# A change to a kernel

A Trainium2 kernel in raw Bass for eight cores. Each change is traced through the code before it is run; then its result is given, and at the end why.

## The inputs

From the reference program:

~~~python
kernel_name = 'mk_recurrent_d1_jaxref_1024_4e6351'
~~~

The reference program's inputs, by name, type and shape, before any split over the cores:

~~~text
L0_attn_x: float32 [2, 8192, 1024]
L0_attn_Wq: float32 [1024, 1024]
L0_attn_bq: float32 [1024]
L0_attn_Wk: float32 [1024, 1024]
L0_attn_bk: float32 [1024]
L0_attn_Wv: float32 [1024, 1024]
L0_attn_bv: float32 [1024]
L0_attn_Wo: float32 [1024, 1024]
L0_attn_bo: float32 [1024]
L0_ffn_W_fc: float32 [4096, 1024]
L0_ffn_ln_w: float32 [4096]
L0_ffn_ln_b: float32 [4096]
L0_ffn_W_proj: float32 [1024, 4096]
~~~

## The kernel

This version passes the check below. Parts that the changes do not touch are left out, as marked.

~~~python
import numpy as np
from contextlib import ExitStack
import ml_dtypes
import concourse.bass as bass
import concourse.mybir as mybir
F32 = mybir.dt.float32
BF16 = mybir.dt.bfloat16
AF = mybir.ActivationFunctionType
ALU = mybir.AluOpType
AXX = mybir.AxisListType.X
D = 1024
HP = 8
FF = 4096
HCN = FF // 128
SEQ = 8192
NG = SEQ // 512
OWN = SEQ // 4
LAG = 4
LN_EPS = 1e-5
ABS_EPS = 1e-6
def build():
    nc = bass.Bass("TRN2", target_bir_lowering=False)
    def inp(name, shape, dt=F32):
        return nc.dram_tensor(name, shape, dt, kind="ExternalInput").ap()
    x_kv = inp("x_kv", [SEQ, D])
    Wq_p = inp("Wq_p", [D, D])
    Wk_p = inp("Wk_p", [D, D])
# ... lines 28 to 32 left out
    bo_r = inp("bo_r", [128, D])
    WfT = inp("WfT", [HCN, 128, D])
    WpT = inp("WpT", [HCN, 128, D])
    lnw_i = inp("lnw", [128, HCN])
    lnb_i = inp("lnb", [128, HCN])
    tabk = inp("tabk", [NG, 128, 4096], BF16)
    tabq = inp("tabq", [4, 128, 4096], BF16)
    ind_i = inp("ind", [128, 1024], BF16)
    mask_i = inp("mask", [128, 512], BF16)
    y = nc.dram_tensor("y", [OWN, D], F32, kind="ExternalOutput").ap()
    K_dram = nc.dram_tensor("K_dram", [HP, 128, SEQ], BF16).ap()
    V_dram = nc.dram_tensor("V_dram", [HP, 128, 64 * 192], BF16).ap()
    xn_dram = nc.dram_tensor("xn_dram", [4, 128, 4096], BF16).ap()
    z_dram = nc.dram_tensor("z_dram", [HCN, 128, OWN], F32).ap()
    wp_dram = nc.dram_tensor("wp_dram", [HCN, 128, D], BF16).ap()
    es = ExitStack()
    def sb(name, shape, dt=F32):
        return es.enter_context(nc.sbuf_tensor(name, shape, dt))
    S = nc.alloc_semaphore
# ... lines 52 to 58 left out
    bvc = sb("bvc", [128, 8])
    lnwc = sb("lnwc", [128, HCN])
    lnbc = sb("lnbc", [128, HCN])
    uacc = sb("uacc", [16, 4])
    udiag = sb("udiag", [16, 16])
# ... lines 64 to 66 left out
    thr = sb("thr", [128, 4])
    Q_sb = sb("Q_sb", [128, HP * OWN], BF16)
    psS = [es.enter_context(nc.psum_tensor(f"psS{i}", [128, 1024], F32)) for i in range(2)]
    pb = [es.enter_context(nc.psum_tensor(f"pb{i}", [128, 512], F32)) for i in range(4)]
    esA = ExitStack()
    sbA = lambda name, shape, dt=F32: esA.enter_context(nc.sbuf_tensor(name, shape, dt))
    ind_s = sbA("ind_s", [128, 1024], BF16)
    Wk_sb = sbA("Wk_sb", [128, 8 * D], BF16)
    Wv_sb = sbA("Wv_sb", [128, 8 * D], BF16)
    Wq_sb = sbA("Wq_sb", [128, 8 * D], BF16)
    xt = sbA("xt", [128, 4 * D])
    xnb = [sbA(f"xnb{i}", [128, D], BF16) for i in range(2)]
    xnT = [sbA(f"xnT{i}", [128, 8 * 512], BF16) for i in range(2)]
    xo = [sbA(f"xo{i}", [128, 8 * 512], BF16) for i in range(2)]
    tab = [sbA(f"tab{i}", [128, 4096], BF16) for i in range(2)]
    kab = [sbA(f"kab{i}", [128, 1024], BF16) for i in range(2)]
    pa = sbA("pa", [128, 1024], BF16)
    pbb = sbA("pbb", [128, 1024], BF16)
    kr = [sbA(f"kr{i}", [128, 1024], BF16) for i in range(2)]
    sq = [sbA(f"sq{i}", [128, 1024], BF16) for i in range(2)]
    Vst = [sbA(f"Vst{i}", [128, 8 * 4 * 192], BF16) for i in range(2)]
    gt = [sbA(f"gt{i}", [128, D]) for i in range(2)]
    gjunk = sbA("gjunk", [128, D], BF16)
    bst = sbA("bst", [128, 4 * 2 * 6])
    mv = [sbA(f"mv{i}", [128, 8]) for i in range(2)]
    lnv = sbA("lnv", [128, 4])
    rst = [sbA(f"rst{i}", [128, 4]) for i in range(2)]
    esA.close()
    esW = ExitStack()
    wfc = esW.enter_context(nc.sbuf_tensor("wfc", [128, HCN * D], BF16))
    acc1 = esW.enter_context(nc.sbuf_tensor("acc1", [128, D], F32))
    acc0 = esW.enter_context(nc.sbuf_tensor("acc0", [128, D], F32))
    esB = ExitStack()
    sbB = lambda name, shape, dt=F32: esB.enter_context(nc.sbuf_tensor(name, shape, dt))
    xn5 = sbB("xn5", [128, 4096], BF16)
    zst = [sbB(f"zst{i}", [128, 512]) for i in range(4)]
    wfb = [sbB(f"wfb{i}", [128, D]) for i in range(2)]
    ta = sbB("ta", [128, D], BF16)
    tb = sbB("tb", [128, D], BF16)
    wpo = [sbB(f"wpo{i}", [128, D], BF16) for i in range(2)]
    Ksb = sbB("Ksb", [128, SEQ], BF16)
    Vsb = sbB("Vsb", [128, 64 * 192], BF16)
    Pb = [sbB(f"Pb{i}", [128, 1024], BF16) for i in range(LAG + 1)]
    rs = sbB("rs", [128, 512])
    cx = sbB("cx", [128, 512])
    esB.close()
    esD = ExitStack()
    sbD = lambda name, shape, dt=F32: esD.enter_context(nc.sbuf_tensor(name, shape, dt))
    zb = [sbD(f"zb{i}", [128, D]) for i in range(3)]
    wo_sb = sbD("wo_sb", [128, 8 * D], BF16)
    bob = sbD("bob", [128, D])
    hT = [sbD(f"hT{i}", [128, HCN * 256], BF16) for i in range(2)]
    t1 = [sbD(f"t1{i}", [128, 512]) for i in range(2)]
    hsq = [sbD(f"hsq{i}", [128, D], BF16) for i in range(2)]
    hs = sbD("hs", [128, D])
    hs1 = sbD("hs1", [128, 256])
    hq1 = sbD("hq1", [128, 512])
    xf = [sbD(f"xf{i}", [128, D]) for i in range(2)]
    out = [sbD(f"out{i}", [128, D]) for i in range(2)]
    meanc = sbD("meanc", [128, 16])
    negmu = sbD("negmu", [128, 16])
    varc = sbD("varc", [128, 16])
    rstdc = sbD("rstdc", [128, 16])
    esD.close()
    esW.close()
    esW2 = ExitStack()
    wpp = esW2.enter_context(nc.sbuf_tensor("wpp", [128, HCN * D], BF16))
    esW2.close()
    s_const = S("const_by_gpsimd")
    q_const = S("q_const")
    q_wk = [S(f"q_wk{i}") for i in range(4)]
    q_wv = S("q_wv")
    q_wq = S("q_wq")
    q_x = [S(f"q_x{i}") for i in range(4)]
    s_bst = S("bn_stats_done")
    s_mv = S("mean_var_done")
    s_lnv = S("ln_of_var")
    s_rst = S("rstd_done")
    s_xn = S("x_normed")
    s_tr = S("x_transposed")
    s_xev = S("xnT_copied")
    s_xo = S("own_xnT_kept")
    q_xn = S("q_xn")
    q_tab = [S("q_tab0"), S("q_tab1")]
    s_k = S("qk_projected")
    s_kev = S("qk_copied")
    s_m = S("rope_products")
    s_rope = S("rotated")
    s_sq = S("squared")
    s_ind = S("norms_summed")
    s_uk = S("k_norms_maxed")
    s_uq = S("q_norms_maxed")
    q_ko = [S("q_ko0"), S("q_ko1")]
    s_v = S("v_projected")
    s_vev = S("v_copied")
    q_vo = [S("q_vo0"), S("q_vo1")]
    q_g = [S("q_g0"), S("q_g1")]
    s_gabs = S("gabs_summed")
    s_gd = S("gamma_dve")
    s_gp = S("gamma_pe")
    s_bd = S("bound_dve")
    s_bp = S("bound_pe")
    s_ba = S("bound_act")
    q_kv = [S(f"q_kv{i}") for i in range(4)]
    s_S = S("scores")
    s_ex = S("exps")
    s_mask = S("masked")
    s_pv = S("pv")
    s_ue = S("unit_copied")
    s_nr = S("unit_norm_steps")
    q_wf = [S("q_wf0"), S("q_wf1")]
    s_tn = S("ternary_steps")
    s_tern = S("ternary_done")
    q_wp = [S("q_wp0"), S("q_wp1")]
    q_xt = S("q_xt")
    s_f = S("fc_done")
    s_zc = S("fc_copied")
    q_z = [S(f"q_z{i}") for i in range(4)]
    q_w2 = S("q_w2")
    q_wo = S("q_wo")
    q_bo = S("q_bo")
    q_zb = [S(f"q_zb{i}") for i in range(3)]
    s_gelu = S("gelu_done")
    s_hsq = S("h_squared")
    s_ha = S("h_added")
    s_hqa = S("h2_summed")
    s_hr = S("h_sums_folded")
    s_cp = S("c_rows_pe")
    s_cc = S("c_rows_copied")
    s_st = S("h_stats_pe")
    s_sd = S("h_stats_dve")
    s_sa = S("h_stats_act")
    q_f = [S("q_f0"), S("q_f1")]
    s_pj = S("proj_done")
    s_t = S("t_steps")
    s_si = S("silu_done")
    s_wo = S("wo_done")
    s_o = S("out_steps")
    q_y = [S("q_y0"), S("q_y1")]
    KU = lambda g, p: 4 * g + 4 * (g // 4) + p
    QU = lambda s, p: 20 * s + 16 + p
    NU = 80
    NST = [16 * s + 16 for s in range(4)]
    UNITS = [(q, s) for q in range(8) for s in range(4)]
    G0 = [0]
    for q, s in UNITS:
        G0.append(G0[-1] + NST[s])
    NSTEP = G0[-1]
    STEPS = [(u, q, s, kc, max(0, kc // 4 - 4 * s)) for u, (q, s) in enumerate(UNITS) for kc in range(NST[s])]
    DIAG = [kc >= 16 * s for (u, q, s, kc, a) in STEPS]
    NDIAG = [0]
    for d in DIAG:
        NDIAG.append(NDIAG[-1] + d)
    FREE = [G for G in range(NSTEP) if not DIAG[G]]
    TILE_STEPS = [(j, i) for j in range(64) for i in range(3 if j < 32 else 6)]
    PREP = {(FREE[n] if n < 96 else FREE[96 + 3 * (n - 96)]): ji for n, ji in enumerate(TILE_STEPS)}
    FILL0, FILL1 = 64, 1184
    def slots(G):
        k = G - G0[STEPS[G][0]]
        return 0 if not FILL0 <= G < FILL1 else 6 if k == LAG else 1
    SLOTS = [slots(G) for G in range(NSTEP)]
    FILL = [8 * 4 * HCN * sum(SLOTS[:G]) // sum(SLOTS) for G in range(NSTEP + 1)]
    FDONE = [next(G for G in range(NSTEP) if FILL[G + 1] >= 8 * n + 8) for n in range(4 * HCN)]
    BLOCKS_AT = {G: [n for n in range(4 * HCN) if FDONE[n] == G] for G in set(FDONE)}
    FREE_AT = {G0[4 * q + 3] + 16 * r + 15: (q + 1, r) for q in range(7) for r in range(4)}
    tr_ps = [psS[0][:, 0:512].bitcast(BF16), psS[0][:, 512:1024].bitcast(BF16)]
    kA, kB = psS[1][:, 0:512], psS[1][:, 512:1024]
    v0, v1 = pb[0], pb[1]
    ku, qu = pb[2], pb[3]
    cA, cB = pb[0], pb[1]
    fps = [pb[2], pb[3]]
    cps = [psS[0][:, 0:512], psS[0][:, 512:1024]]
    stp, sqp = pb[0], pb[1][:, 0:512]
    wop = [psS[1][:, 0:512], psS[1][:, 512:1024]]
    def proj_over(e):
        e.wait_ge(s_ind, NU)
        e.wait_ge(s_vev, 8 * NG)
        e.wait_ge(s_xo, NG)
        e.wait_ge(s_gabs, 64)
        e.wait_ge(s_uk, 2 * NG)
        e.wait_ge(s_bd, 4)
        e.wait_ge(s_gd, 3)
        e.wait_ge(q_ko[0], 16 * 32)
        e.wait_ge(q_ko[1], 16 * 32)
        e.wait_ge(q_vo[0], 16 * 8)
        e.wait_ge(q_vo[1], 16 * 8)
        e.wait_ge(q_xn, 16 * 4)
    def attn_over(e):
        e.wait_ge(s_pv, NSTEP)
        e.wait_ge(s_nr, 12 * 32)
    def ffn1_over(e):
        e.wait_ge(s_f, 4 * HCN)
        e.wait_ge(s_zc, 4 * HCN)
        for i in range(4):
            e.wait_ge(q_z[i], 16 * HCN)
    def prep_over(e):
        e.wait_ge(s_tern, 64)
        e.wait_ge(q_wp[0], 16 * 16)
        e.wait_ge(q_wp[1], 16 * 16)
    def sync_program(e):
        def load_x(g, sub):
            if g:
                e.wait_ge(s_xn, 4 * (g - 1) + sub + 1)
            r0 = 512 * g + 128 * sub
            e.dma_start(out=xt[:, sub * D:(sub + 1) * D], in_=x_kv[r0:r0 + 128, :]).then_inc(q_x[sub], 16)
        def load_tab(t):
            s, r = divmod(t, 5)
            if t >= 2:
                e.wait_ge(s_rope, 4 * (t - 1))
            src = tabq[s] if r == 4 else tabk[4 * s + r]
            e.dma_start(out=tab[t % 2][:], in_=src).then_inc(q_tab[t % 2], 16)
        def store_k(g, p):
            n = 4 * g + p
            e.wait_ge(s_rope, KU(g, p) + 1)
            e.dma_start(out=K_dram.rearrange("(r f) p c -> f p r c", f=4)[p][:, :, g * 512:(g + 1) * 512],
                        in_=kr[n % 2][:].rearrange("p (r c) -> p r c", r=2)).then_inc(q_ko[n % 2], 16)
        for sub in range(4):
            load_x(0, sub)
        e.dma_start(out=bkc[:], in_=bk_c).then_inc(q_const, 16)
        e.dma_start(out=bqc[:], in_=bq_c).then_inc(q_const, 16)
        e.dma_start(out=ind_s[:], in_=ind_i).then_inc(q_const, 16)
        load_tab(0)
        for sub in range(4):
            load_x(1, sub)
        load_tab(1)
        e.dma_start(out=bvc[:], in_=bv_c).then_inc(q_const, 16)
        e.dma_start(out=lnwc[:], in_=lnw_i).then_inc(q_const, 16)
        e.dma_start(out=lnbc[:], in_=lnb_i).then_inc(q_const, 16)
        e.dma_start(out=masks[:], in_=mask_i).then_inc(q_const, 16)
        for g in range(NG):
            t = g + g // 4
            store_k(g, 0)
            if g + 2 < NG:
                load_x(g + 2, 0)
                load_x(g + 2, 1)
            store_k(g, 1)
            if g + 2 < NG:
                load_x(g + 2, 2)
                load_x(g + 2, 3)
            store_k(g, 2)
            store_k(g, 3)
            if t + 2 < 20:
                load_tab(t + 2)
            e.wait_ge(s_vev, 8 * (g + 1))
            e.dma_start(out=V_dram.rearrange("q p (c v) -> p q c v", v=192)[:, :, 4 * g:4 * g + 4, :],
                        in_=Vst[g % 2][:].rearrange("p (q c v) -> p q c v", q=8, c=4)).then_inc(q_vo[g % 2], 16)
            if g % 4 == 3 and t + 3 < 20:
                load_tab(t + 3)
        proj_over(e)
        def load_kv(q, r):
            e.dma_start(out=Ksb[:, 2048 * r:2048 * (r + 1)],
                        in_=K_dram[q, :, 2048 * r:2048 * (r + 1)]).then_inc(q_kv[r], 16)
            e.dma_start(out=Vsb[:, 16 * 192 * r:16 * 192 * (r + 1)],
                        in_=V_dram[q, :, 16 * 192 * r:16 * 192 * (r + 1)]).then_inc(q_kv[r], 16)
        for r in range(4):
            load_kv(0, r)
        e.dma_start(out=xn5[:], in_=xn_dram[0]).then_inc(q_xt, 16)
        for G in range(NSTEP):
            for n in BLOCKS_AT.get(G, []):
                tt, hc = divmod(n, HCN)
                e.wait_ge(s_zc, n + 1)
                e.dma_start(out=z_dram[hc, :, tt * 512:(tt + 1) * 512], in_=zst[n % 4][:]).then_inc(q_z[n % 4], 16)
                if hc == HCN - 1 and tt + 1 < 4:
                    e.wait_ge(s_f, n + 1)
                    e.dma_start(out=xn5[:], in_=xn_dram[tt + 1]).then_inc(q_xt, 16)
            if G in FREE_AT:
                e.wait_ge(s_pv, G + 1)
                load_kv(*FREE_AT[G])
        ffn1_over(e)
        prep_over(e)
        for i in range(8):
            e.dma_start(out=wpp[:].rearrange("p (c n) -> p c n", c=HCN)[:, 4 * i:4 * i + 4, :],
                        in_=wp_dram.rearrange("c p n -> p c n")[:, 4 * i:4 * i + 4, :]).then_inc(q_w2, 16)
        def load_xf(tc):
            if tc >= 2:
                e.wait_ge(s_o, 8 * (tc - 1))
            e.dma_start(out=xf[tc % 2][:], in_=x_kv[tc * 512:tc * 512 + 128, :]).then_inc(q_f[tc % 2], 16)
        attn_over(e)
        load_xf(0)
        load_xf(1)
        for tc in range(16):
            e.wait_ge(s_o, 8 * (tc + 1))
            e.dma_start(out=y[tc * 128:(tc + 1) * 128, :], in_=out[tc % 2][:]).then_inc(q_y[tc % 2], 16)
            if tc + 2 < 16:
                load_xf(tc + 2)
        e.wait_ge(q_y[0], 16 * 8)
        e.wait_ge(q_y[1], 16 * 8)
    def gpsimd_program(e):
        e.memset(identb[:], 0.0).then_inc(s_const, 1)
        e.wait_ge(s_const, 1)
        e.affine_select(out=identb[:], in_=identb[:], compare_op=ALU.not_equal, fill=1.0, base=0,
                        pattern=[[-1, 128]], channel_multiplier=1)
        e.memset(epscol[:], LN_EPS)
        e.memset(uacc[:], 0.0).then_inc(s_const, 1)
        wv = lambda w: w.rearrange("(c p) n -> p c n", p=128)
# ... lines 362 to 373 left out
        def load_g(j):
            if j >= 2:
                e.wait_ge(s_gabs, j - 1)
            src = WfT[j] if j < 32 else WpT[j - 32]
            e.dma_start(out=gt[j % 2][:], in_=src).then_inc(q_g[j % 2], 16)
        for g in range(NG):
            s, k = divmod(g, 4)
            e.wait_ge(s_xev, 4 * g + 1)
            if k == 0 and s >= 2:
                e.wait_ge(s_k, QU(s - 2, 3) + 1)
                e.wait_ge(q_xn, 16 * (s - 1))
            e.tensor_copy(out=xo[s % 2][:].rearrange("p (f t) -> p f t", f=8)[:, :, 128 * k:128 * (k + 1)],
                          in_=xnT[g % 2][:].rearrange("p (f t) -> p f t", f=8)[:, :, 0:128]).then_inc(s_xo, 1)
            if k == 3:
                e.wait_ge(s_xo, 4 * (s + 1))
                e.dma_start(out=xn_dram[s], in_=xo[s % 2][:]).then_inc(q_xn, 16)
            for j in range(4 * g, 4 * g + 4):
                load_g(j)
        proj_over(e)
        def load_w(j):
            src = WfT[j] if j < 32 else WpT[j - 32]
            e.dma_start(out=wfb[j % 2][:], in_=src).then_inc(q_wf[j % 2], 16)
        e.memset(acc1[:], 0.0)
        e.memset(acc0[:], 0.0).then_inc(s_const, 1)
        load_w(0)
        load_w(1)
        for j in range(64):
            e.wait_ge(s_tern, j + 1)
            if j >= 32:
                e.dma_start(out=wp_dram[j - 32], in_=wpo[j % 2][:]).then_inc(q_wp[j % 2], 16)
            if j + 2 < 64:
                load_w(j + 2)
        ffn1_over(e)
        prep_over(e)
        e.dma_start(out=wo_sb[:].rearrange("p (c n) -> p c n", c=8),
                    in_=Wo.rearrange("(c p) n -> p c n", p=128)).then_inc(q_wo, 16)
        e.dma_start(out=bob[:], in_=bo_r).then_inc(q_bo, 16)
        def load_z(k):
            b, i = divmod(k, 8)
            if k >= 3:
                e.wait_ge(s_gelu, k - 2)
            e.dma_start(out=zb[k % 3][:].rearrange("p (c t) -> p c t", c=4),
                        in_=z_dram.rearrange("c p t -> p c t")[:, 4 * i:4 * i + 4, 256 * b:256 * (b + 1)]
                        ).then_inc(q_zb[k % 3], 16)
        for k in range(3):
            load_z(k)
        for k in range(61):
            load_z(k + 3)
    def tensor_program(e):
        e.wait_ge(s_const, 2)
        def transpose_x(g, sub):
            w = 4 * g + sub
            e.wait_ge(s_xn, w + 1)
            if w >= 2:
                e.wait_ge(s_xev, w - 1)
            for fc in range(8):
                tr = e.transpose(tr_ps[w % 2][:, fc * 128:(fc + 1) * 128], xnb[w % 2][:, fc * 128:(fc + 1) * 128],
                                 identb[:])
            tr.then_inc(s_tr, 1)
        def project_k(g, p):
            u = KU(g, p)
            if p == 0:
                e.wait_ge(s_xev, 4 * (g + 1))
            if g == 0:
                e.wait_ge(q_wk[p], 16)
            if u:
                e.wait_ge(s_kev, 2 * (u - 1) if p == 0 and g % 4 == 0 else 2 * u)
            for ab, bank in ((0, kA), (1, kB)):
                for fc in range(8):
                    c = fc * D + 256 * p + 128 * ab
                    mm = e.matmul(bank, Wk_sb[:, c:c + 128], xnT[g % 2][:, fc * 512:(fc + 1) * 512],
                                  start=(fc == 0), stop=(fc == 7))
            mm.then_inc(s_k, 1)
        def project_q(s, p):
            u = QU(s, p)
            banks = (kA, kB) if p % 2 == 0 else (v0[:], v1[:])
            if p == 0:
                e.wait_ge(s_xo, 4 * (s + 1))
                e.wait_ge(q_wq, 16)
                e.wait_ge(s_kev, 2 * u)
            elif p == 1:
# ... lines 455 to 477 left out
        def norms(u, p, bank):
            e.wait_ge(s_sq, u + 1)
            e.matmul(bank[:], ind_s[:, 128 * p:128 * (p + 1)], sq[u % 2][:, 0:512], start=(p == 0), stop=False)
            e.matmul(bank[:], ind_s[:, 512 + 128 * p:512 + 128 * (p + 1)], sq[u % 2][:, 512:1024],
                     start=False, stop=(p == 3)).then_inc(s_ind, 1)
# ... lines 483 to 500 left out
            project_k(g, 2)
            norms(KU(g, 1), 1, ku)
            if more:
                transpose_x(g + 1, 2)
            project_v(g, 2)
            if more:
                transpose_x(g + 1, 3)
            project_k(g, 3)
            norms(KU(g, 2), 2, ku)
            project_v(g, 3)
            if g % 4 == 3:
                s = g // 4
                if s:
                    e.wait_ge(s_uq, 2 * s)
                project_q(s, 0)
                norms(KU(g, 3), 3, ku)
                project_q(s, 1)
                norms(QU(s, 0), 0, qu)
                project_q(s, 2)
                norms(QU(s, 1), 1, qu)
                project_q(s, 3)
                norms(QU(s, 2), 2, qu)
                norms(QU(s, 3), 3, qu)
        e.wait_ge(s_bd, 2)
        e.matmul(pb[2][:, 0:16], ones_f[0:16, :], udiag[:], start=True, stop=True).then_inc(s_bp, 1)
        e.wait_ge(s_gd, 1)
        e.matmul(pb[3][:, 0:2], ones_f[:], gs2[:], start=True, stop=True).then_inc(s_gp, 1)
        proj_over(e)
        def scores(G):
            u, q, s, kc, a = STEPS[G]
            if G >= 2:
                e.wait_ge(s_ex, G - 1)
            if kc % 16 == 0 and kc // 16 == s:
                e.wait_ge(q_kv[s], 32 * (q + 1))
            b = psS[G % 2]
            qc = q * OWN + s * 512
            e.matmul(b[:, 128 * a:512], Ksb[0:64, 128 * kc:128 * (kc + 1)], Q_sb[0:64, qc + 128 * a:qc + 512],
                     start=True, stop=True)
            e.matmul(b[:, 512 + 128 * a:1024], Ksb[64:128, 128 * kc:128 * (kc + 1)],
                     Q_sb[64:128, qc + 128 * a:qc + 512], start=True, stop=True,
                     tile_position=(64, 0)).then_inc(s_S, 1)
        def weigh(G):
            u, q, s, kc, a = STEPS[G]
            if DIAG[G]:
                e.wait_ge(s_mask, NDIAG[G + 1])
            else:
                e.wait_ge(s_ex, G + 1)
            first, last = kc == 0, kc == NST[s] - 1
            if first and u:
                e.wait_ge(s_ue, u)
            P = Pb[G % (LAG + 1)]
            e.matmul(cA[:, 128 * a:512], Vsb[:, 192 * kc:192 * kc + 128], P[:, 128 * a:512], start=first, stop=last)
            e.matmul(cB[:, 128 * a:512], Vsb[:, 192 * kc + 64:192 * kc + 192], P[:, 512 + 128 * a:1024],
                     start=first, stop=last).then_inc(s_pv, 1)
        def ffn_in(k):
            n, fc = divmod(k, 8)
            tt, hc = divmod(n, HCN)
            if fc == 0:
                if hc == 0:
                    e.wait_ge(q_xt, 16 * (tt + 1))
                if tt == 0:
                    e.wait_ge(s_tern, hc + 1)
                if n >= 2:
                    e.wait_ge(s_zc, n - 1)
            mm = e.matmul(fps[n % 2][:], wfc[:, hc * D + fc * 128:hc * D + (fc + 1) * 128],
                          xn5[:, fc * 512:(fc + 1) * 512], start=(fc == 0), stop=(fc == 7))
            if fc == 7:
                mm.then_inc(s_f, 1)
        for G in range(NSTEP + LAG):
            if G < NSTEP:
                scores(G)
                for k in range(FILL[G], FILL[G + 1]):
                    ffn_in(k)
            if G >= LAG:
# ... lines 575 to 577 left out
        for i, a in enumerate((acc1, acc1, acc0, acc0)):
            if i >= 2:
                e.wait_ge(s_cc, i - 1)
            e.matmul(cps[i % 2], ones_f[:], a[:, 512 * (i % 2):512 * (i % 2) + 512],
                     start=True, stop=True).then_inc(s_cp, 1)
        def out_proj(k):
            tc, half = divmod(k, 2)
# ... lines 585 to 590 left out
            for cc in range(8):
                mm = e.matmul(wop[half], Q_sb[:, cc * OWN + tc * 128:cc * OWN + (tc + 1) * 128],
                              wo_sb[:, cc * D + half * 512:cc * D + (half + 1) * 512],
                              start=(cc == 0), stop=(cc == 7))
            mm.then_inc(s_wo, 1)
        def ffn_out(k):
            tc, half = divmod(k, 2)
            b = tc // 2
            if k == 0:
                e.wait_ge(q_w2, 16 * 8)
                e.wait_ge(s_zc, 4 * HCN)
            if k >= 2:
                e.wait_ge(s_t, 2 * k - 3)
            for hc in range(HCN):
                if k % 4 == 0 and hc % 4 == 0:
                    if k == 0 and hc:
                        sum_squares(hc // 4 - 1)
                    e.wait_ge(s_gelu, 8 * b + hc // 4 + 1)
                c = hc * 256 + (tc % 2) * 128
                mm = e.matmul(fps[half][:], hT[b % 2][:, c:c + 128],
                              wpp[:, hc * D + half * 512:hc * D + (half + 1) * 512],
                              start=(hc == 0), stop=(hc == HCN - 1))
            mm.then_inc(s_pj, 1)
        def sum_squares(k):
            i = k % 8
            e.wait_ge(s_hsq, k + 1)
            if i == 0 and k:
                e.wait_ge(s_hr, 2 * (k // 8))
            e.matmul(sqp, ones_b[:], hsq[k % 2][:, 0:512], start=(i == 0), stop=False)
            e.matmul(sqp, ones_b[:], hsq[k % 2][:, 512:1024], start=False, stop=(i == 7)).then_inc(s_hqa, 1)
        def stats(b):
# ... lines 622 to 626 left out
            for t in range(2):
                c = 2 * b + t
                e.matmul(stp[:, c:c + 1], hs1[:, 128 * t:128 * (t + 1)], ones_f[:, 0:1], start=True, stop=True)
                e.matmul(stp[:, 16 + c:17 + c], hq1[:, 128 * t:128 * (t + 1)], ones_f[:, 0:1],
                         start=True, stop=False)
                mm = e.matmul(stp[:, 16 + c:17 + c], hq1[:, 256 + 128 * t:256 + 128 * (t + 1)], ones_f[:, 0:1],
                              start=False, stop=True)
            mm.then_inc(s_st, 1)
        out_proj(0)
# ... lines 636 to 648 left out
    def scalar_program(e):
        e.wait_ge(s_const, 2)
        def rstd(g):
            e.wait_ge(s_mv, 4 * (g + 1))
            if g:
                e.wait_ge(s_rst, g)
            if g >= 2:
                e.wait_ge(s_xn, 4 * (g - 1))
            e.activation(out=lnv[:], in_=mv[g % 2][:].rearrange("p (s k) -> p s k", k=2)[:, :, 1], func=AF.Ln,
                         bias=epscol[:]).then_inc(s_lnv, 1)
            e.wait_ge(s_lnv, g + 1)
            e.activation(out=rst[g % 2][:], in_=lnv[:], func=AF.Exp, scale=-0.5).then_inc(s_rst, 1)
        def copy_x(g, sub):
            w = 4 * g + sub
            e.wait_ge(s_tr, w + 1)
            if sub == 0 and g >= 2:
                e.wait_ge(s_xo, g - 1)
            e.copy(out=xnT[g % 2][:].rearrange("p (f t) -> p f t", f=8)[:, :, sub * 128:(sub + 1) * 128],
                   in_=tr_ps[w % 2].rearrange("p (f t) -> p f t", f=8)).then_inc(s_xev, 1)
        def copy_qk(u, p, banks, bias):
            e.wait_ge(s_k, u + 1)
            if u >= 2:
                e.wait_ge(s_m, u - 1)
            for ab in range(2):
                e.activation(out=kab[u % 2][:, 512 * ab:512 * (ab + 1)], in_=banks[ab], func=AF.Identity,
                             bias=bias[:, 2 * p + ab:2 * p + ab + 1]).then_inc(s_kev, 1)
        def copy_v(g, sub):
            v = 4 * g + sub
            e.wait_ge(s_v, v + 1)
            if sub == 0 and g >= 2:
                e.wait_ge(q_vo[g % 2], 16 * (g // 2))
            for half, bank in ((0, v0), (1, v1)):
                dst = Vst[g % 2][:].rearrange("p (q c k d) -> p q c k d", q=8, c=4, k=3)
                e.copy(out=dst[:, 4 * half:4 * half + 4, sub, 0:3:2, :],
                       in_=bank[:].rearrange("p (q k d) -> p q k d", q=4, k=2)).then_inc(s_vev, 1)
        def gabs(j):
            e.wait_ge(q_g[j % 2], 16 * (j // 2 + 1))
            if j:
                e.wait_ge(s_gabs, j)
            e.activation(out=gjunk[:], in_=gt[j % 2][:], func=AF.Abs, accum_out=gsum[:, j:j + 1]).then_inc(s_gabs, 1)
        rstd(0)
        for sub in range(4):
# ... lines 691 to 703 left out
            copy_v(g, 1)
            if more:
                copy_x(g + 1, 1)
            gabs(4 * g + 1)
            copy_qk(KU(g, 2), 2, (kA, kB), bkc)
            if more:
                copy_x(g + 1, 2)
            copy_v(g, 2)
            if more:
                copy_x(g + 1, 3)
            gabs(4 * g + 2)
            copy_qk(KU(g, 3), 3, (kA, kB), bkc)
            copy_v(g, 3)
            gabs(4 * g + 3)
            if g % 4 == 3:
                for p in range(4):
                    copy_qk(QU(g // 4, p), p, (kA, kB) if p % 2 == 0 else (v0[:], v1[:]), bqc)
        e.wait_ge(s_bd, 3)
        e.activation(out=bias8[:], in_=bias8[:], func=AF.Ln).then_inc(s_ba, 1)
        e.wait_ge(s_ba, 1)
        e.activation(out=bias8[:], in_=bias8[:], func=AF.Exp, scale=0.5).then_inc(s_ba, 1)
        proj_over(e)
        for G in range(NSTEP):
            u, q, s, kc, a = STEPS[G]
            e.wait_ge(s_S, G + 1)
            if G > LAG:
                e.wait_ge(s_pv, G - LAG)
            e.activation(out=Pb[G % (LAG + 1)][:].rearrange("p (h t) -> p h t", h=2)[:, :, 128 * a:512],
                         in_=psS[G % 2][:].rearrange("p (h t) -> p h t", h=2)[:, :, 128 * a:512],
                         func=AF.Exp, scale=0.125, bias=bias8[:, q:q + 1]).then_inc(s_ex, 1)
        def gelu(k):
            b, i = divmod(k, 8)
            h = hT[b % 2][:, 1024 * i:1024 * (i + 1)]
            e.wait_ge(q_zb[k % 3], 16 * (k // 3 + 1))
            if i == 0 and b >= 2:
                e.wait_ge(s_pj, 4 * (b - 1))
                e.wait_ge(s_ha, 8 * (b - 1))
            e.activation(out=h, in_=zb[k % 3][:], func=AF.Gelu).then_inc(s_gelu, 1)
            if k == 0:
                e.wait_ge(s_pv, NSTEP)
            if k >= 2:
                e.wait_ge(s_hqa, k - 1)
            e.wait_ge(s_gelu, k + 1)
            e.activation(out=hsq[k % 2][:], in_=h, func=AF.Square).then_inc(s_hsq, 1)
        def rstd_h(b):
            e.wait_ge(s_sd, 4 * (b + 1))
            e.activation(out=varc[:, 2 * b:2 * b + 2], in_=varc[:, 2 * b:2 * b + 2], func=AF.Ln,
                         bias=epscol[:]).then_inc(s_sa, 1)
            e.wait_ge(s_sa, 2 * b + 1)
            e.activation(out=rstdc[:, 2 * b:2 * b + 2], in_=varc[:, 2 * b:2 * b + 2], func=AF.Exp,
                         scale=-0.5).then_inc(s_sa, 1)
        def gate(k):
            tc, half = divmod(k, 2)
            e.wait_ge(s_t, 2 * k + 2)
            if half == 0 and tc >= 2:
                e.wait_ge(q_y[tc % 2], 16 * (tc // 2))
            e.activation(out=out[tc % 2][:, 512 * half:512 * (half + 1)], in_=t1[k % 2][:], func=AF.Tanh,
                         scale=0.5).then_inc(s_si, 1)
        for k in range(8):
            gelu(k)
        e.wait_ge(s_nr, 12 * 32)
        for b in range(8):
            more = b + 1 < 8
            if more:
                gelu(8 * b + 8)
                gelu(8 * b + 9)
            rstd_h(b)
            if more:
                gelu(8 * b + 10)
                gelu(8 * b + 11)
            gate(4 * b)
# ... lines 775 to 783 left out
    def vector_program(e):
# ... lines 785 to 801 left out
        def normalise(g, sub):
            w = 4 * g + sub
            e.wait_ge(s_rst, g + 1)
            if w >= 2:
                e.wait_ge(s_tr, w - 1)
            e.tensor_scalar(out=xnb[w % 2][:], in0=xt[:, sub * D:(sub + 1) * D], scalar1=mv[g % 2][:, 2 * sub:2 * sub + 1],
                            scalar2=rst[g % 2][:, sub:sub + 1], op0=ALU.subtract, op1=ALU.mult).then_inc(s_xn, 1)
# ... lines 809 to 828 left out
        def rotate_k(g, p):
            n = 4 * g + p
            if n >= 2:
                e.wait_ge(q_ko[n % 2], 16 * (n // 2))
            rotate(KU(g, p), p, g + g // 4, kr[n % 2][:].rearrange("p (k t) -> p k t", k=2))
        def rotate_q(s, p):
            rotate(QU(s, p), p, 5 * s + 4,
                   Q_sb[:].rearrange("p (k f t) -> p f k t", k=2, f=4)[:, p, :, s * 512:(s + 1) * 512])
        def max_k(g):
            e.wait_ge(s_ind, KU(g, 3) + 1)
            e.reduce_max(uacc[:, 2:3], ku[0:16, :], axis=AXX).then_inc(s_uk, 1)
            e.wait_ge(s_uk, 2 * g + 1)
            e.tensor_max(uacc[:, 0:1], uacc[:, 0:1], uacc[:, 2:3]).then_inc(s_uk, 1)
        def max_q(s):
            e.wait_ge(s_ind, QU(s, 3) + 1)
            e.reduce_max(uacc[:, 3:4], qu[0:16, :], axis=AXX).then_inc(s_uq, 1)
            e.wait_ge(s_uq, 2 * s + 1)
            e.tensor_max(uacc[:, 1:2], uacc[:, 1:2], uacc[:, 3:4]).then_inc(s_uq, 1)
# ... lines 847 to 856 left out
            if more:
                normalise(g + 1, 0)
                normalise(g + 1, 1)
            rotate_k(g, 1)
            if more:
                normalise(g + 1, 2)
                normalise(g + 1, 3)
            rotate_k(g, 2)
            rotate_k(g, 3)
            if g % 4 == 3:
                s = g // 4
                rotate_q(s, 0)
                max_k(g)
                for p in range(1, 4):
                    rotate_q(s, p)
                max_q(s)
        e.wait_ge(s_uk, 2 * NG)
        e.wait_ge(s_uq, 8)
        e.tensor_mul(uacc[:, 2:3], uacc[:, 0:1], uacc[:, 1:2]).then_inc(s_bd, 1)
        e.wait_ge(s_bd, 1)
        e.tensor_scalar_mul(udiag[:], identb[0:16, 0:16], uacc[:, 2:3]).then_inc(s_bd, 1)
        e.wait_ge(s_gabs, 64)
        e.reduce_sum(gs2[:], gsum[:].rearrange("p (w j) -> p w j", w=2), axis=AXX).then_inc(s_gd, 1)
        e.wait_ge(s_bp, 1)
        e.reduce_max(bias8[:], pb[2][:, 0:16].rearrange("p (q h) -> p q h", h=2), axis=AXX).then_inc(s_bd, 1)
        e.wait_ge(s_gp, 1)
        e.tensor_scalar(out=thr[:, 0:2], in0=pb[3][:, 0:2], scalar1=0.5 / (D * FF), scalar2=0.5 * ABS_EPS,
                        op0=ALU.mult, op1=ALU.add).then_inc(s_gd, 1)
        e.wait_ge(s_gd, 2)
        e.tensor_scalar_mul(thr[:, 2:4], thr[:, 0:2], -1.0).then_inc(s_gd, 1)
        e.wait_ge(s_ba, 2)
        e.tensor_scalar_mul(bias8[:], bias8[:], -0.125).then_inc(s_bd, 1)
        proj_over(e)
        def ternary(j, i):
            w, b = j // 32, j % 2
            hc = j % 32
            n = 2 * j if w == 0 else 64 + 5 * hc
            if i == 0:
                e.wait_ge(q_wf[b], 16 * (j // 2 + 1))
                if j:
                    e.wait_ge(s_tern, j)
                e.tensor_scalar(out=ta[:], in0=wfb[b][:], scalar1=thr[:, w:w + 1], scalar2=None,
                                op0=ALU.is_gt).then_inc(s_tn, 1)
            elif i == 1:
                e.tensor_scalar(out=tb[:], in0=wfb[b][:], scalar1=thr[:, 2 + w:3 + w], scalar2=None,
                                op0=ALU.is_lt).then_inc(s_tn, 1)
            elif i == 2 and w == 0:
                e.wait_ge(s_tn, n + 2)
                e.tensor_sub(wfc[:, hc * D:(hc + 1) * D], ta[:], tb[:]).then_inc(s_tern, 1)
            elif i == 2:
                e.wait_ge(s_tn, n + 2)
                e.tensor_sub(ta[:], ta[:], tb[:]).then_inc(s_tn, 1)
            elif i == 3:
                if hc == 0:
                    e.wait_ge(s_const, 4)
                if hc >= 2:
                    e.wait_ge(q_wp[b], 16 * (hc // 2))
                e.wait_ge(s_tn, n + 3)
                e.tensor_scalar_mul(wpo[b][:], ta[:], lnwc[:, hc:hc + 1]).then_inc(s_tn, 1)
            elif i == 4:
                e.wait_ge(s_tn, n + 3)
                e.scalar_tensor_tensor(out=acc0[:], in0=ta[:], scalar=lnbc[:, hc:hc + 1], in1=acc0[:],
                                       op0=ALU.mult, op1=ALU.add).then_inc(s_tn, 1)
            else:
                e.wait_ge(s_tn, n + 4)
                e.tensor_add(acc1[:], acc1[:], wpo[b][:]).then_inc(s_tern, 1)
        def unit_copy(u):
            e.wait_ge(s_pv, G0[u + 1])
            if u:
                e.wait_ge(s_nr, 12 * u)
            e.tensor_copy(out=rs[0:64, :], in_=cA[64:128, :])
            e.tensor_copy(out=rs[64:128, :], in_=cB[0:64, :])
            e.tensor_copy(out=cx[0:64, :], in_=cA[0:64, :])
            e.tensor_copy(out=cx[64:128, :], in_=cB[64:128, :]).then_inc(s_ue, 1)
        def unit_norm(u, i):
            q, s = UNITS[u]
            k, step = divmod(i, 3)
            c = slice(128 * k, 128 * (k + 1))
            qc = q * OWN + s * 512 + 128 * k
            if step == 0:
                e.wait_ge(s_ue, u + 1)
                e.reciprocal(out=rs[:, c], in_=rs[:, c]).then_inc(s_nr, 1)
            elif step == 1:
                e.wait_ge(s_nr, 12 * u + i)
                e.tensor_mul(cx[:, c], cx[:, c], rs[:, c]).then_inc(s_nr, 1)
            else:
                e.wait_ge(s_nr, 12 * u + i)
                e.tensor_scalar_add(Q_sb[:, qc:qc + 128], cx[:, c], bvc[:, q:q + 1]).then_inc(s_nr, 1)
        def ffn_copy(n):
            e.wait_ge(s_f, n + 1)
            if n >= 4:
                e.wait_ge(q_z[n % 4], 16 * (n // 4))
            e.tensor_copy(out=zst[n % 4][:], in_=fps[n % 2][:]).then_inc(s_zc, 1)
        for G in range(NSTEP):
            u, q, s, kc, a = STEPS[G]
            k = G - G0[u]
            for n in BLOCKS_AT.get(G, []):
                ffn_copy(n)
            if u and k == LAG - 1:
                unit_copy(u - 1)
            if DIAG[G]:
                e.wait_ge(s_ex, G + 1)
                P = Pb[G % (LAG + 1)][:].rearrange("p (h t) -> p h t", h=2)[:, :, 128 * a:128 * (a + 1)]
                i = kc % 4
                m = masks[:, 128 * i:128 * (i + 1)].rearrange("p (h t) -> p h t", h=1).broadcast_to([128, 2, 128])
                e.tensor_mul(P, P, m).then_inc(s_mask, 1)
            if u and LAG <= k < LAG + 12:
                unit_norm(u - 1, k - LAG)
            if G in PREP:
                ternary(*PREP[G])
        unit_copy(31)
        for i in range(12):
            unit_norm(31, i)
        for i, d in enumerate((acc1, acc1, acc0, acc0)):
            e.wait_ge(s_cp, i + 1)
            e.tensor_copy(out=d[:, 512 * (i % 2):512 * (i % 2) + 512], in_=cps[i % 2]).then_inc(s_cc, 1)
        e.wait_ge(q_bo, 16)
        def add_h(k):
            b, i = divmod(k, 8)
            h = hT[b % 2][:, 1024 * i:1024 * (i + 1)]
            e.wait_ge(s_gelu, k + 1)
            if i == 0:
                if b:
                    e.wait_ge(s_hr, 2 * b)
                e.tensor_copy(out=hs[:], in_=h).then_inc(s_ha, 1)
            else:
                e.wait_ge(s_ha, k)
                e.tensor_add(hs[:], hs[:], h).then_inc(s_ha, 1)
        def fold(b):
            e.wait_ge(s_ha, 8 * (b + 1))
            if b:
                e.wait_ge(s_st, b)
            e.reduce_sum(hs1[:], hs[:].rearrange("p (c t) -> p t c", c=4), axis=AXX).then_inc(s_hr, 1)
            e.wait_ge(s_hqa, 8 * (b + 1))
            e.tensor_copy(out=hq1[:], in_=sqp).then_inc(s_hr, 1)
        def h_stats(b):
            c = slice(2 * b, 2 * b + 2)
            e.wait_ge(s_st, b + 1)
            e.tensor_scalar_mul(meanc[:, c], stp[:, 2 * b:2 * b + 2], 1.0 / FF).then_inc(s_sd, 1)
            e.wait_ge(s_sd, 4 * b + 1)
            e.tensor_scalar_mul(negmu[:, c], meanc[:, c], -1.0).then_inc(s_sd, 1)
            e.tensor_mul(meanc[:, c], meanc[:, c], meanc[:, c]).then_inc(s_sd, 1)
            e.wait_ge(s_sd, 4 * b + 3)
            e.scalar_tensor_tensor(out=varc[:, c], in0=stp[:, 16 + 2 * b:18 + 2 * b], scalar=1.0 / (128 * FF),
                                   in1=meanc[:, c], op0=ALU.mult, op1=ALU.subtract).then_inc(s_sd, 1)
        def gate_in(k):
# ... lines 1003 to 1008 left out
            if k >= 2:
                e.wait_ge(s_o, 4 * (k - 1))
            e.scalar_tensor_tensor(out=t[:], in0=acc1[:, c], scalar=negmu[:, tc:tc + 1], in1=fps[half][:],
                                   op0=ALU.mult, op1=ALU.add).then_inc(s_t, 1)
            e.wait_ge(s_t, 2 * k + 1)
# ... lines 1014 to 1068 left out
BF = ml_dtypes.bfloat16
def kv_rows(m):
    rows = []
    for g in range(NG):
        for t in [m] + [i for i in range(4) if i != m]:
            rows.append(np.arange((4 * g + t) * 128, (4 * g + t + 1) * 128))
    return np.concatenate(rows)
def own_rows(m):
    return np.concatenate([np.arange((4 * g + m) * 128, (4 * g + m + 1) * 128) for g in range(NG)])
def eo_perm():
    i = np.arange(D // 2).reshape(4, 1, 128)
    return np.concatenate([2 * i, 2 * i + 1], axis=1).reshape(D)
def rope_tables(pos):
    i = np.arange(D // 2, dtype=np.float32)
    fc = np.power(np.float32(10000.0), -2.0 * i / np.float32(D)).astype(np.float32)
    n = len(pos) // 512
    ang = pos.astype(np.float32)[None, :] * fc[:, None]
    cs = np.stack([np.cos(ang), np.sin(ang)], axis=0).reshape(2, 4, 128, n, 512)
    return np.ascontiguousarray(cs.transpose(3, 2, 1, 0, 4)).reshape(n, 128, 4096).astype(BF)
def prep_core(inp, c):
# ... lines 1089 to 1102 left out
    return {
# ... lines 1104 to 1111 left out
        "bo_r": np.ascontiguousarray(np.broadcast_to(f("L0_attn_bo"), (128, D))),
        "WfT": np.ascontiguousarray(Wf.reshape(HCN, 128, 8, 128).transpose(0, 3, 2, 1)).reshape(HCN, 128, D),
        "WpT": np.ascontiguousarray(Wp.T).reshape(HCN, 128, D),
        "lnw": np.ascontiguousarray(f("L0_ffn_ln_w").reshape(HCN, 128).T),
        "lnb": np.ascontiguousarray(f("L0_ffn_ln_b").reshape(HCN, 128).T),
        "tabk": rope_tables(rows),
        "tabq": rope_tables(own_rows(m)),
# ... lines 1119 to 1121 left out
_CACHE = {}
def _get_nc():
    if "nc" not in _CACHE:
        _CACHE["nc"] = build()
    return _CACHE["nc"]
def kernel(**inputs):
    from concourse.bass_utils import run_bass_kernel_spmd
    nc = _get_nc()
    in_maps = [prep_core(inputs, c) for c in range(8)]
    res = run_bass_kernel_spmd(nc, in_maps, core_ids=list(range(8)))
    out = np.zeros((2, SEQ, D), np.float32)
    for c in range(8):
        b, m = divmod(c, 4)
        out[b][own_rows(m)] = res.results[c]["y"]
    return out
~~~

## The check

Each version is built for the chip and then run in the instruction-level simulator with its race detector on. The run must end, and the outputs must be finite and agree with the reference within bounds. A version can fail by a data race, a semaphore race, a deadlock, NaN or inf, wrong values, a read of memory that it has not written, or a refusal by the build. The simulator fills memory that was never written with NaN and refuses most reads of bytes that still belong to an earlier tile. The race detector takes semaphore waits and drains, with what follows from them, as order. Queue order serves between TensorE's matmuls and transposes, except in the row-tile case below; on another engine it does not order a compute instruction's write after an earlier compute instruction's read, whatever the distance. It also counts as data races, when nothing orders them, two engines on one PSUM bank and 32-partition quadrant, reads included; two matmuls from different row tiles of one tiling mode into one bank and quadrant; and two Pool instructions in which different Q7 cores both read or both write the same 16 partitions, the cores being counted from each operand's start partition. A wait on an engine's compute instruction covers its earlier compute instructions. Most reads of SBUF or PSUM bytes last written under another tensor's name are refused, padding included.

## Change 1, to the kernel above

~~~diff
--- before.py
+++ after.py
@@ -99,12 +99,12 @@
     esB = ExitStack()
     sbB = lambda name, shape, dt=F32: esB.enter_context(nc.sbuf_tensor(name, shape, dt))
     xn5 = sbB("xn5", [128, 4096], BF16)
-    zst = [sbB(f"zst{i}", [128, 512]) for i in range(4)]
+    zst = [sbB(f"zst{i}", [128, 512]) for i in range(2)]
     wfb = [sbB(f"wfb{i}", [128, D]) for i in range(2)]
     ta = sbB("ta", [128, D], BF16)
     tb = sbB("tb", [128, D], BF16)
     wpo = [sbB(f"wpo{i}", [128, D], BF16) for i in range(2)]
-    Ksb = sbB("Ksb", [128, SEQ], BF16)
+    Kz = [sbB(f"Kz{i}", [128, SEQ], BF16) for i in range(2)]
     Vsb = sbB("Vsb", [128, 64 * 192], BF16)
     Pb = [sbB(f"Pb{i}", [128, 1024], BF16) for i in range(LAG + 1)]
     rs = sbB("rs", [128, 512])
@@ -112,7 +112,7 @@
     esB.close()
     esD = ExitStack()
     sbD = lambda name, shape, dt=F32: esD.enter_context(nc.sbuf_tensor(name, shape, dt))
-    zb = [sbD(f"zb{i}", [128, D]) for i in range(3)]
+    zb = [sbD(f"zb{i}", [128, D]) for i in range(2)]
     wo_sb = sbD("wo_sb", [128, 8 * D], BF16)
     bob = sbD("bob", [128, D])
     hT = [sbD(f"hT{i}", [128, HCN * 256], BF16) for i in range(2)]
@@ -172,6 +172,7 @@
     s_ex = S("exps")
     s_mask = S("masked")
     s_pv = S("pv")
+    s_kz = S("key_zeros")
     s_ue = S("unit_copied")
     s_nr = S("unit_norm_steps")
     q_wf = [S("q_wf0"), S("q_wf1")]
@@ -181,11 +182,11 @@
     q_xt = S("q_xt")
     s_f = S("fc_done")
     s_zc = S("fc_copied")
-    q_z = [S(f"q_z{i}") for i in range(4)]
+    q_z = [S(f"q_z{i}") for i in range(2)]
     q_w2 = S("q_w2")
     q_wo = S("q_wo")
     q_bo = S("q_bo")
-    q_zb = [S(f"q_zb{i}") for i in range(3)]
+    q_zb = [S(f"q_zb{i}") for i in range(2)]
     s_gelu = S("gelu_done")
     s_hsq = S("h_squared")
     s_ha = S("h_added")
@@ -257,8 +258,8 @@
     def ffn1_over(e):
         e.wait_ge(s_f, 4 * HCN)
         e.wait_ge(s_zc, 4 * HCN)
-        for i in range(4):
-            e.wait_ge(q_z[i], 16 * HCN)
+        for i in range(2):
+            e.wait_ge(q_z[i], 16 * 4 * HCN // 2)
     def prep_over(e):
         e.wait_ge(s_tern, 64)
         e.wait_ge(q_wp[0], 16 * 16)
@@ -314,8 +315,9 @@
                 load_tab(t + 3)
         proj_over(e)
         def load_kv(q, r):
-            e.dma_start(out=Ksb[:, 2048 * r:2048 * (r + 1)],
-                        in_=K_dram[q, :, 2048 * r:2048 * (r + 1)]).then_inc(q_kv[r], 16)
+            for h in range(2):
+                e.dma_start(out=Kz[h][64 * h:64 * h + 64, 2048 * r:2048 * (r + 1)],
+                            in_=K_dram[q, 64 * h:64 * h + 64, 2048 * r:2048 * (r + 1)]).then_inc(q_kv[r], 16)
             e.dma_start(out=Vsb[:, 16 * 192 * r:16 * 192 * (r + 1)],
                         in_=V_dram[q, :, 16 * 192 * r:16 * 192 * (r + 1)]).then_inc(q_kv[r], 16)
         for r in range(4):
@@ -325,7 +327,7 @@
             for n in BLOCKS_AT.get(G, []):
                 tt, hc = divmod(n, HCN)
                 e.wait_ge(s_zc, n + 1)
-                e.dma_start(out=z_dram[hc, :, tt * 512:(tt + 1) * 512], in_=zst[n % 4][:]).then_inc(q_z[n % 4], 16)
+                e.dma_start(out=z_dram[hc, :, tt * 512:(tt + 1) * 512], in_=zst[n % 2][:]).then_inc(q_z[n % 2], 16)
                 if hc == HCN - 1 and tt + 1 < 4:
                     e.wait_ge(s_f, n + 1)
                     e.dma_start(out=xn5[:], in_=xn_dram[tt + 1]).then_inc(q_xt, 16)
@@ -410,15 +412,13 @@
         e.dma_start(out=bob[:], in_=bo_r).then_inc(q_bo, 16)
         def load_z(k):
             b, i = divmod(k, 8)
-            if k >= 3:
-                e.wait_ge(s_gelu, k - 2)
-            e.dma_start(out=zb[k % 3][:].rearrange("p (c t) -> p c t", c=4),
+            if k >= 2:
+                e.wait_ge(s_gelu, k - 1)
+            e.dma_start(out=zb[k % 2][:].rearrange("p (c t) -> p c t", c=4),
                         in_=z_dram.rearrange("c p t -> p c t")[:, 4 * i:4 * i + 4, 256 * b:256 * (b + 1)]
-                        ).then_inc(q_zb[k % 3], 16)
-        for k in range(3):
+                        ).then_inc(q_zb[k % 2], 16)
+        for k in range(64):
             load_z(k)
-        for k in range(61):
-            load_z(k + 3)
     def tensor_program(e):
         e.wait_ge(s_const, 2)
         def transpose_x(g, sub):
@@ -531,14 +531,15 @@
             if G >= 2:
                 e.wait_ge(s_ex, G - 1)
             if kc % 16 == 0 and kc // 16 == s:
-                e.wait_ge(q_kv[s], 32 * (q + 1))
+                e.wait_ge(q_kv[s], 48 * (q + 1))
+                if q == 0:
+                    e.wait_ge(s_kz, 2 * (s + 1))
             b = psS[G % 2]
             qc = q * OWN + s * 512
-            e.matmul(b[:, 128 * a:512], Ksb[0:64, 128 * kc:128 * (kc + 1)], Q_sb[0:64, qc + 128 * a:qc + 512],
-                     start=True, stop=True)
-            e.matmul(b[:, 512 + 128 * a:1024], Ksb[64:128, 128 * kc:128 * (kc + 1)],
-                     Q_sb[64:128, qc + 128 * a:qc + 512], start=True, stop=True,
-                     tile_position=(64, 0)).then_inc(s_S, 1)
+            rq = Q_sb[:, qc + 128 * a:qc + 512]
+            e.matmul(b[:, 128 * a:512], Kz[0][:, 128 * kc:128 * (kc + 1)], rq, start=True, stop=True)
+            e.matmul(b[:, 512 + 128 * a:1024], Kz[1][:, 128 * kc:128 * (kc + 1)], rq,
+                     start=True, stop=True).then_inc(s_S, 1)
         def weigh(G):
             u, q, s, kc, a = STEPS[G]
             if DIAG[G]:
@@ -734,11 +735,11 @@
         def gelu(k):
             b, i = divmod(k, 8)
             h = hT[b % 2][:, 1024 * i:1024 * (i + 1)]
-            e.wait_ge(q_zb[k % 3], 16 * (k // 3 + 1))
+            e.wait_ge(q_zb[k % 2], 16 * (k // 2 + 1))
             if i == 0 and b >= 2:
                 e.wait_ge(s_pj, 4 * (b - 1))
                 e.wait_ge(s_ha, 8 * (b - 1))
-            e.activation(out=h, in_=zb[k % 3][:], func=AF.Gelu).then_inc(s_gelu, 1)
+            e.activation(out=h, in_=zb[k % 2][:], func=AF.Gelu).then_inc(s_gelu, 1)
             if k == 0:
                 e.wait_ge(s_pv, NSTEP)
             if k >= 2:
@@ -887,6 +888,9 @@
         e.wait_ge(s_ba, 2)
         e.tensor_scalar_mul(bias8[:], bias8[:], -0.125).then_inc(s_bd, 1)
         proj_over(e)
+        for r in range(4):
+            for h in range(2):
+                e.memset(Kz[h][64 - 64 * h:128 - 64 * h, 2048 * r:2048 * (r + 1)], 0.0).then_inc(s_kz, 1)
         def ternary(j, i):
             w, b = j // 32, j % 2
             hc = j % 32
@@ -944,9 +948,9 @@
                 e.tensor_scalar_add(Q_sb[:, qc:qc + 128], cx[:, c], bvc[:, q:q + 1]).then_inc(s_nr, 1)
         def ffn_copy(n):
             e.wait_ge(s_f, n + 1)
-            if n >= 4:
-                e.wait_ge(q_z[n % 4], 16 * (n // 4))
-            e.tensor_copy(out=zst[n % 4][:], in_=fps[n % 2][:]).then_inc(s_zc, 1)
+            if n >= 2:
+                e.wait_ge(q_z[n % 2], 16 * (n // 2))
+            e.tensor_copy(out=zst[n % 2][:], in_=fps[n % 2][:]).then_inc(s_zc, 1)
         for G in range(NSTEP):
             u, q, s, kc, a = STEPS[G]
             k = G - G0[u]
~~~

### Trace

1. The hunks in diff order.
- `zst` goes from four to two [128,512] fp32 buffers; `Ksb` becomes `Kz[0]`, `Kz[1]`, each [128,8192] bf16.
- `zb` goes from three to two [128,1024] fp32.
- New semaphore `s_kz`; `q_z` goes 4 to 2, `q_zb` 3 to 2.
- `ffn1_over` waits on two `q_z` for 16*4*HCN//2 = 1024.
- `load_kv` issues two 64-partition key DMAs plus the V DMA, 48 per load on `q_kv[r]`.
- The z store uses `zst[n % 2]`, `q_z[n % 2]`.
- `load_z` waits `s_gelu` at k-1 from k=2 and loops 64 times.
- `scores` waits 48*(q+1) and, for q=0, `s_kz`; both matmuls contract over 128 partitions.
- `gelu` indexes by k%2.
- The vector program memsets the unused halves of `Kz`.
- `ffn_copy` uses two slots.

2. Space, in bytes per partition. Is the new peak too large? W is 65536+4096+4096 = 73728. New B: xn5 8192, zst 4096, wfb 8192, ta and tb 4096, wpo 4096, Kz 32768, Vsb 24576, Pb 10240, rs and cx 4096, which is 100352. W+B = 174080. Phase A sums to 172336: ind_s 2048, weights 49152, xt 16384, xnb 4096, xnT, xo and tab 49152, kab 4096, pa and pbb 4096, kr 4096, sq 4096, Vst 24576, gt 8192, gjunk 2048, small ones 304. W+D is now 73728+93440 = 167168. So the peak rises by 1744 over a build that passes.
The persistent part has declarations left out (lines 52 to 58 and 64 to 66). Taking the used names at the shapes their uses imply (identb 256, ones_f 512, ones_b 256, masks 1024, bkc, bqc, bvc 96, lnwc and lnbc 256, gsum 256, udiag 64, the rest under 100) gives about 2.8 KB, plus Q_sb 32768: about 35564. Total about 209644 against about 208 KiB, which the Trainium skill's SBUF page leaves usable. About 3.2 KB remain, enough for any small padding.

3. Overlay of D on B. Offsets from the end of W. B: xn5 0, zst 8192, wfb 12288, ta 20480, tb 22528, wpo 24576, Kz0 28672, Kz1 45056, Vsb 61440, Pb 86016, rs 96256, cx 98304. D: zb 0, wo_sb 8192, bob 24576, hT0 28672, hT1 45056, t1 61440, hsq 65536, hs 69632, hs1 73728, hq1 74752, xf 76800, out 84992, statistics 93184 to 93440.
The Pool loads of zb, wo_sb and bob wait only `ffn1_over` and `prep_over`, and attention may still run. Do they reach the keys? bob ends at 28672, exactly where Kz0 begins. The bytes below belong to xn5 (`s_f` 128), zst (`q_z` 1024 each), wfb, ta, tb (`s_tern` 64) and wpo (`q_wp`). All are covered.

4. hT0 now lies on Kz0, and `gelu(0)` writes it before `e.wait_ge(s_pv, NSTEP)`. Scalar has by then waited `e.wait_ge(s_S, G + 1)` for every G, and that increment sits on the second score matmul; it covers both matmuls' key reads. The key DMAs and memsets are ordered ahead through the tensor engine's own `q_kv` and `s_kz` waits. hT1 on Kz1 is first written by `gelu(8)`, after `s_nr` 384. hsq on Vsb follows the `s_pv` wait. t1 and hs are written by vector after `unit_copy(31)` waited `s_pv` for all steps. xf follows `attn_over`; out and the scalar statistics come after scalar's `s_nr` wait. rs and cx are under nothing in D. Some code that uses these D buffers is left out and unchanged.

5. Who writes each Kz byte before a score reads it? Kz0 partitions 0-63 come by DMA h=0, partitions 64-127 by `e.memset(Kz[0][64:128, ...])`. Kz1 takes 64-127 by DMA h=1 and 0-63 by memset. The memset order is (r0,h0),(r0,h1),(r1,h0) and so on, so `s_kz` ≥ 2*(s+1) covers both halves of chunk s. In q=0, s=0 reads chunk 0 after 2; s=3 reads chunk 3 after 8, chunks 0 to 2 having been waited for by earlier units. Later q reload only the DMA halves, so the zeros stay.

6. Do the memsets collide with phase A? From the W base, Kz spans 102400 to 135168: the end of xo, then tab, kab, pa, pbb, kr, and half of sq. Vector runs `proj_over(e)` first. `s_ind` 80 means all norms have read sq and, before the last of them on TensorE, `project_q` has read xo, and norms wait `s_sq`; `s_xo` and `q_xn` cover the copies into xo and its stores; `q_ko` covers the kr stores. Could vector's own earlier reads of tab, kab, pa and pbb be unordered with the memset? The rotate body is left out; its last reads precede the rotated results that the squares and so `s_ind` follow, and waits on vector's semaphores close transitively. The DMA key loads touch the same old region after the same `proj_over` on sync. The memset halves and DMA halves share no partition.

7. `q_kv` counts. Load q on chunk r adds 3*16 = 48. At q=0 the wait is 48, at q=3 192, at q=7 384. Can load q+1 feed the wait of q? It is issued after `s_pv` ≥ G+1 with G = G0[4q+3]+16r+15. That weigh follows `scores` of the same step on the tensor queue, and chunk r's wait for q came at unit (q, r) or earlier. No early increment, and no read of the old chunk is pending: s=3 uses chunk r last at that step.

8. Values. `rq` takes all 128 partitions of Q_sb. Rows 64-127 meet zeros in Kz0, rows 0-63 meet zeros in Kz1, so each sum equals the former 64-row one, provided Q is finite. Both halves of Q_sb were already read as moving data. `unit_norm` writes only the previous unit's columns. The outputs go to the two separate banks of `b`, K=128, N ≤ 512, bf16 both sides: legal. No row tiles remain here. Vector memsets of SBUF at starts 0 and 64 are legal; so are 64-partition DMAs.

9. zst with two slots. `ffn_copy(2)` waits `q_z[0]` ≥ 16, store 0; `ffn_copy(65)` waits `q_z[1]` ≥ 512, 32 stores; `ffn_copy(127)` waits `q_z[1]` ≥ 1008, 63 stores. Each slot has one store in flight, and the final 1024 is 64 stores.
Does the shallower ring deadlock? Vector at FDONE[n] needs store n-2, and sync may first wait `s_pv` at a FREE_AT step before FDONE[n-2]. Sixteen matmuls at about 0.81 per slot, with a 6-slot step at most once per 16 steps, take about 14 or more steps. The weigh needed runs in tensor iteration G'+4, well before FDONE[n], and any `ffn_in` there needs at most `s_zc` n-1, already given by vector. Masks and unit copies for those steps are behind vector too. The cycle does not form.

10. zb. `load_z(2)` waits `s_gelu` ≥ 1, `load_z(63)` waits 62 (gelu 61, same slot). `gelu(63)` waits `q_zb[1]` ≥ 512, 32 loads. 64 loads in all, as 3+61 was. Pool has no other wait after these, so scalar is fed; Square reads hT, not zb.

11. Nothing found fails. The riskiest new access is the score matmul's read of the zeroed half of Kz, closed by `e.wait_ge(s_kz, 2 * (s + 1))`; next is the hT0 overlay on Kz0, closed by scalar's `s_S` waits and the exact 28672 alignment. Left uncertain are the small unseen declarations and the rotate body. The forecast is a pass.

Verdict before the run: it passes the check (chance of passing: 88 in 100).

### Result

The version passed the check. It also gave the right result on a Trainium2 chip.

## Why change 1 passed

A near version failed with a data race:

~~~text
RaceCondition: Single-core race (core 0)
READ(Kz0) without proper synchronization with prior op WRITE(bob) that updates q_bo to 16, but this READ only waited on q_bo >= 0. The prior op is SDMA packets on SWDGE queue 0 (qPoolDynamic) engines 0,1,2,3,4,5,6,7,8,9,10,11,12,13,14,15 (#171 on engine 0).
Prior Instruction I-25800 :  PL DMACopy out=[dt.float32@bob_set:[[1024, 128], [1, 1024]]] in=[dt.float32@bo_r_set:[[1024, 128], [1, 1024]]] queue=qPoolDynamic mode=Copy oob_is_err=True cce_op=AluOpType.bypass single_packet=False ant_dge_precooked=False  update:S[q_bo]+=16
[cut]
~~~

From that version to this one:

~~~diff
--- before.py
+++ after.py
@@ -113,5 +113,5 @@
     esD = ExitStack()
     sbD = lambda name, shape, dt=F32: esD.enter_context(nc.sbuf_tensor(name, shape, dt))
-    zb = [sbD(f"zb{i}", [128, D]) for i in range(3)]
+    zb = [sbD(f"zb{i}", [128, D]) for i in range(2)]
     wo_sb = sbD("wo_sb", [128, 8 * D], BF16)
     bob = sbD("bob", [128, D])
@@ -187,5 +187,5 @@
     q_wo = S("q_wo")
     q_bo = S("q_bo")
-    q_zb = [S(f"q_zb{i}") for i in range(3)]
+    q_zb = [S(f"q_zb{i}") for i in range(2)]
     s_gelu = S("gelu_done")
     s_hsq = S("h_squared")
@@ -413,13 +413,11 @@
         def load_z(k):
             b, i = divmod(k, 8)
-            if k >= 3:
-                e.wait_ge(s_gelu, k - 2)
-            e.dma_start(out=zb[k % 3][:].rearrange("p (c t) -> p c t", c=4),
+            if k >= 2:
+                e.wait_ge(s_gelu, k - 1)
+            e.dma_start(out=zb[k % 2][:].rearrange("p (c t) -> p c t", c=4),
                         in_=z_dram.rearrange("c p t -> p c t")[:, 4 * i:4 * i + 4, 256 * b:256 * (b + 1)]
-                        ).then_inc(q_zb[k % 3], 16)
-        for k in range(3):
+                        ).then_inc(q_zb[k % 2], 16)
+        for k in range(64):
             load_z(k)
-        for k in range(61):
-            load_z(k + 3)
     def tensor_program(e):
         e.wait_ge(s_const, 2)
@@ -738,9 +736,9 @@
             b, i = divmod(k, 8)
             h = hT[b % 2][:, 1024 * i:1024 * (i + 1)]
-            e.wait_ge(q_zb[k % 3], 16 * (k // 3 + 1))
+            e.wait_ge(q_zb[k % 2], 16 * (k // 2 + 1))
             if i == 0 and b >= 2:
                 e.wait_ge(s_pj, 4 * (b - 1))
                 e.wait_ge(s_ha, 8 * (b - 1))
-            e.activation(out=h, in_=zb[k % 3][:], func=AF.Gelu).then_inc(s_gelu, 1)
+            e.activation(out=h, in_=zb[k % 2][:], func=AF.Gelu).then_inc(s_gelu, 1)
             if k == 0:
                 e.wait_ge(s_pv, NSTEP)
~~~

The break would most easily come where the later phase's buffers lie over `Kz0`. Pool loads `zb`, `wo_sb` and `bob` after only `ffn1_over(e)` and `prep_over(e)`, which do not wait for the last scores: the FFN matmuls counted by `s_f` end before step `FILL1` = 1184 of 1280.

Counted from the end of `wpp`'s and `wfc`'s shared block plus `acc1` and `acc0`, `Kz0` starts at 8192+4096+8192+4096+4096 = 28672 bytes. With `for i in range(2)` on `zb`, `bob` spans 24576 to 28672 and stops exactly there. Below it lie only `xn5`, `zst`, `wfb`, `ta`, `tb` and `wpo`, and those two waits cover them all.

The near version kept three `zb` buffers. `bob` then lay at 28672 to 32768, on the first 4096 bytes of `Kz0`. Its message names exactly that: READ(`Kz0`) against WRITE(`bob`) on `qPoolDynamic`, with `q_bo` waited only to 0. The reader's instruction is cut; likely a score matmul.

In the passing kernel the same three `zb` were safe, since four `zst` put `Ksb` at 32768, where `bob` ended. The rule comes from the message and the code: overlaid bytes need waits or drains from which it follows that the other side's accesses are complete, and here no byte of `bob` lies on `Kz0`.

The trace in hindsight. Step 3 decided it: it laid both phases out in bytes and found `bob` ending at 28672, "exactly where Kz0 begins", with every buffer below covered by the two waits. Steps 2 and 6 rest partly on left-out lines: the sizes of small persistent tensors, and the rotate body. The pass settles both doubts for this program: it fitted, and the detector saw no race between the memsets and the earlier phase. The zst ring of step 9 did not deadlock.

To carry over. When a change shrinks or grows a buffer in one of two hand-overlaid phases, recompute the byte offsets of both and check that each early load of the later phase lands only on buffers its own waits cover.
